# A change to a kernel

A Trainium2 kernel in raw Bass. Each change is traced through the code before it is run; then its result is given, and at the end why.

## The inputs

From the reference program:

~~~python
kernel_name = 'mk_adj_resnorm_d1_adj_r2_10e70f'
_drawn_inputs = setup_inputs
def setup_inputs(seed: int=0):
    np.random.seed(seed)
    _w = jnp.asarray
    def _rec_inputs():
        import jax
        import jax.numpy as jnp
        _gk = jax.random.key(seed)
        x = 7.22e-05 + 1 * jax.random.normal(jax.random.fold_in(_gk, 1), (64, 128, 256), jnp.float32)
        _a = jax.random.bernoulli(jax.random.fold_in(_gk, 2), 0.125, (128, 128))
        _a = jnp.logical_or(_a, jnp.swapaxes(_a, -1, -2))
        _a = jnp.logical_or(_a, jnp.eye(128, dtype=bool))
        _af = _a.astype(jnp.float32)
        _af = _af * jax.random.uniform(jax.random.fold_in(_gk, 3), (128, 128), jnp.float32, 0.05, 0.00390622)
        adj = _af
        return (x, adj)
    x, adj = _rec_inputs()
    def _L0_gnn_setup():
        import jax, jax.numpy as jnp
        import numpy as np
        B, N, D, T = (64, 128, 256, 3)
        def _lin(v, W, b):
            return jnp.einsum('...i,oi->...o', v, W) + b
        key = jax.random.key(seed)
        ks = jax.random.split(key, 12)
        s2 = 1.0 / np.sqrt(2 * D)
        s1 = 1.0 / np.sqrt(D)
        return {'x': jax.random.normal(ks[0], (B, N, D), jnp.float32), 'in_mat': jax.random.uniform(ks[1], (N, N), jnp.float32) / N, 'out_mat': jax.random.uniform(ks[2], (N, N), jnp.float32) / N, 'w3_w': jax.random.normal(ks[3], (D, 2 * D), jnp.float32) * s2, 'w3_b': jnp.zeros((D,), jnp.float32), 'u3_w': jax.random.normal(ks[4], (D, D), jnp.float32) * s1, 'u3_b': jnp.zeros((D,), jnp.float32), 'w4_w': jax.random.normal(ks[5], (D, 2 * D), jnp.float32) * s2, 'w4_b': jnp.zeros((D,), jnp.float32), 'w5_w': jax.random.normal(ks[6], (D, 2 * D), jnp.float32) * s2, 'w5_b': jnp.zeros((D,), jnp.float32), 'u5_w': jax.random.normal(ks[7], (D, D), jnp.float32) * s1, 'u5_b': jnp.zeros((D,), jnp.float32)}
    _L0_gnn_all = _L0_gnn_setup()
    _L0_gnn_in = {k: v for k, v in _L0_gnn_all.items() if k in ('w3_w', 'w3_b', 'u3_w', 'u3_b', 'w4_w', 'w4_b', 'w5_w', 'w5_b', 'u5_w', 'u5_b')}
    del _L0_gnn_all
    return {'x': x, 'adj': adj, 'L0_gnn_w3_w': _L0_gnn_in['w3_w'], 'L0_gnn_w3_b': _L0_gnn_in['w3_b'], 'L0_gnn_u3_w': _L0_gnn_in['u3_w'], 'L0_gnn_u3_b': _L0_gnn_in['u3_b'], 'L0_gnn_w4_w': _L0_gnn_in['w4_w'], 'L0_gnn_w4_b': _L0_gnn_in['w4_b'], 'L0_gnn_w5_w': _L0_gnn_in['w5_w'], 'L0_gnn_w5_b': _L0_gnn_in['w5_b'], 'L0_gnn_u5_w': _L0_gnn_in['u5_w'], 'L0_gnn_u5_b': _L0_gnn_in['u5_b']}
def setup_inputs(seed=0):
    import zlib
    import numpy as np
    out = dict(_drawn_inputs(seed))
    spreads = {'L0_gnn_w3_b': (0.0, 0.442),
     'L0_gnn_u3_b': (0.0, 0.387),
     'L0_gnn_w4_b': (0.0, 0.8),
     'L0_gnn_w5_b': (0.0, 0.1),
     'L0_gnn_u5_b': (0.0, 0.1)}
    factors = {'L0_gnn_w4_w': 3.296}
    for name, (base, spread) in spreads.items():
        noise = np.random.default_rng([zlib.crc32(name.encode()), seed]).standard_normal(out[name].shape)
        drawn = base * np.exp(spread * noise) if base else spread * noise
        out[name] = jnp.asarray(drawn.astype(out[name].dtype))
    for name, factor in factors.items():
        out[name] = (out[name] * factor).astype(out[name].dtype)
    return out
~~~

## The kernel

This version passes the check below. Parts that the changes do not touch are left out, as marked.

~~~python
from contextlib import ExitStack
import concourse.bass as bass
from concourse import mybir
F32 = mybir.dt.float32
F32R = mybir.dt.float32r
# ... lines 6 to 12 stand in the diff
    B, N, D = x.shape
    ROWS = 512
    GB = ROWS // N
    C = D // P
# ... lines 17 to 28 stand in the diff
    ctx = ExitStack()
    with ctx:
        def sb(name, shape, dt=F32):
            return ctx.enter_context(nc.sbuf_tensor(name, shape, dt))
        def ps(name):
            return ctx.enter_context(nc.psum_tensor(name, [P, 2, ROWS], F32))
        def sem(name):
            return ctx.enter_context(nc.semaphore(name))
        ident = sb("ident", [P, P])
        neg_half = sb("neg_half", [P, GB])
        wide = [sb(f"wide{k}", [P, C, 2 * D]) for k in range(3)]
        square = [sb(f"square{k}", [P, C, D]) for k in range(2)]
        wsum = [sb(f"wsum{k}", [P, C, D]) for k in range(3)]
        adj_in = sb("adj_in", [P, N])
        bias_rows = sb("bias_rows", [5 * C, P])
        bias_in = sb("bias_in", [P, 5, C])
        bias = sb("bias", [P, 3, C])
        wt_hi = [sb(f"wt_hi{k}", [P, C, D], F32R) for k in range(5)]
        wt_lo = [sb(f"wt_lo{k}", [P, C, D], F32R) for k in range(5)]
# ... lines 48 to 69 stand in the diff
        rh = sb("rh", [P, C, ROWS])
# ... lines 71 to 77 stand in the diff
            return t[:, :, h * HALF:(h + 1) * HALF]
        def by_chunk(bank):
            return bank.rearrange("p (c r) -> p c r", c=C)
        def by_batch(bank):
            return bank.rearrange("p (b d) -> p b d", b=HB)
        w_loaded = [sem(f"w_loaded{k}") for k in range(5)]
        adj_loaded, bias_loaded = sem("adj_loaded"), sem("bias_loaded")
        ident_zero, ident_ready, neg_half_ready = sem("ident_zero"), sem("ident_ready"), sem("neg_half_ready")
        adjT_ready = sem("adjT_ready")
        wsum_ready, bias_ready = sem("wsum_ready"), sem("bias_ready")
# ... lines 88 to 100 stand in the diff
        neg_mean_ready = [sem(f"neg_mean_ready{q}") for q in range(SLOTS)]
# ... lines 102 to 107 stand in the diff
        a_hi_ready = sem("a_hi_ready")
        a_lo_ready = sem("a_lo_ready")
        u_ready = sem("u_ready")
        u_copied = sem("u_copied")
        rpre_ready = sem("rpre_ready")
        rsum_ready = sem("rsum_ready")
        r_ready = sem("r_ready")
        zpre_ready = sem("zpre_ready")
        z_ready = sem("z_ready")
        rh_ready = sem("rh_ready")
        rh_hi_ready = sem("rh_hi_ready")
        rh_lo_ready = sem("rh_lo_ready")
        vpre_ready = sem("vpre_ready")
        v_ready = sem("v_ready")
# ... lines 122 to 183 stand in the diff
                nc.tensor.matmul(dst, lhs_lo, rhs_hi, start=first, stop=False, skip_group_check=True)
                nc.tensor.matmul(dst, lhs_hi, rhs_lo, start=False, stop=False, skip_group_check=True)
                return nc.tensor.matmul(dst, lhs_hi, rhs_hi, start=False, stop=last, skip_group_check=True)
            def dense(dst, k, oc, hi, lo, start, stop):
                for kc in range(C):
                    cols = slice(oc * P, (oc + 1) * P)
# ... lines 190 to 220 stand in the diff
                pe.wait_ge(hT_hi_ready, C * frames(i, j))
# ... lines 222 to 249 stand in the diff
                    dense(ps_uz, W3, oc, aT_hi, aT_lo, False, True).then_inc(zpre_ready, 1)
# ... lines 251 to 260 stand in the diff
                pe.wait_ge(rh_hi_ready, C * frames(i, j))
                pe.wait_ge(rh_lo_ready, C * frames(i, j))
                for oc in range(C):
                    dense(ps_v, U5, oc, rh_hi, rh_lo, False, True).then_inc(vpre_ready, 1)
            def transpose_weight(k):
                if k in (U3, U5):
                    pe.wait_ge(w_loaded[k], DMA)
                    src = square[k - U3]
                else:
                    pe.wait_ge(wsum_ready, (W4, W3, W5).index(k) + 1)
                    src = wsum[k]
                dst = wt_bank[k].rearrange("p (c o) -> p c o", c=C)
                for kc in range(C):
                    for oc in range(C):
                        done = nc.tensor.transpose(dst[:, kc, oc * P:(oc + 1) * P],
                                                   src[:, oc, kc * P:(kc + 1) * P], ident[:, :])
                done.then_inc(wt_transposed, 1)
# ... lines 278 to 284 stand in the diff
                transpose_weight(U3)
                pe.wait_ge(adjT_ready, 1)
                aggregate(0, 0)
                transpose_weight(W4)
                weight_ready(U3)
                u_product(0, 0)
                pe.wait_ge(bias_loaded, 5 * DMA)
                nc.tensor.transpose(bias_bank, bias_rows[:, :],
                                    ident[0:5 * C, 0:5 * C]).then_inc(bias_transposed, 1)
# ... lines 294 to 300 stand in the diff
                transpose_weight(U5)
# ... lines 302 to 341 stand in the diff
            def h_high(i, j, c):
                if j < SLOTS:
                    act.wait_ge(xT_ready[j], i + 1)
                else:
                    act.wait_ge(h_ready, C * frames(i, j - SLOTS) - 1 + c)
                nc.scalar.copy(hT_hi[:, c, :], h_of(j)[:, c, :]).then_inc(hT_hi_ready, 1)
            def copy_u(i, j):
                for oc in range(C):
                    act.wait_ge(u_ready, C * frames(i, j) - 1 + oc)
                    nc.scalar.copy(u_sb[:, oc, :], ps_uz[:, oc, :]).then_inc(u_copied, 1)
            def tanh_v(i, j):
                for oc in range(C):
                    act.wait_ge(vpre_ready, C * frames(i, j) - 1 + oc)
                    nc.scalar.activation(ps_v[:, oc, :], ps_v[:, oc, :], ACT.Tanh,
# ... lines 356 to 381 stand in the diff
                if following:
                    split_first_half(*following)
            def weight_high(k):
                act.wait_ge(wt_transposed, PREPARED.index(k) + 1)
                nc.scalar.copy(wt_hi[k][:, :, :], wt_bank[k].rearrange("p (c o) -> p c o", c=C))\
                  .then_inc(wt_hi_ready, 1)
            act.dma_start(square[0][:, :, :], u3_w.rearrange("(c p) i -> p c i", p=P)).then_inc(w_loaded[U3], DMA)
            act.dma_start(square[1][:, :, :], u5_w.rearrange("(c p) i -> p c i", p=P)).then_inc(w_loaded[U5], DMA)
            for n, b in enumerate((w3_b, u3_b, w4_b, w5_b, u5_b)):
                act.dma_start(bias_rows[C * n:C * (n + 1), :], b.rearrange("(c p) -> c p", p=P)).then_inc(bias_loaded, DMA)
            act.wait_ge(adj_transposed, 1)
            nc.scalar.copy(adjT[:, :], adj_bank).then_inc(adjT_ready, 1)
            weight_high(U3)
            for c in range(C):
                h_high(0, 0, c)
            for hf in range(2):
                a_high(0, 0, hf)
            weight_high(W4)
            copy_u(0, 0)
            act.wait_ge(bias_transposed, 1)
            nc.scalar.copy(bias_in[:, :, :], bias_bank.rearrange("p (n c) -> p n c", c=C)).then_inc(bias_copied, 1)
            weight_high(W3)
            weight_high(W5)
            weight_high(U5)
# ... lines 406 to 442 stand in the diff
                                        ALU.subtract).then_inc(a_lo_ready, 1)
            def v_minus_h(i, j, c):
                dve.wait_ge(v_ready, C * frames(i, j) - 1 + c)
                nc.vector.tensor_tensor(dz[:, c, :], ps_v[:, c, :], h_of(j)[:, c, :],
# ... lines 447 to 466 stand in the diff
                nc.vector.tensor_tensor(rh_lo[:, c, :], rh[:, c, :], f32(rh_hi[:, c, :]),
                                        ALU.subtract).then_inc(rh_lo_ready, 1)
            def h_low(i, j, c):
# ... lines 470 to 476 stand in the diff
                if before:
                    bi, bj = frame_before(i, j)
                    v_minus_h(bi, bj, 0)
                    times_z(bi, bj, 0)
                    v_minus_h(bi, bj, 1)
                    new_h(bi, bj, 0)
                    times_z(bi, bj, 1)
                add_u(i, j, 0)
                if before:
                    new_h(bi, bj, 1)
                add_u(i, j, 1)
                for c in range(C):
                    if following:
                        h_low(*following, c)
# ... lines 491 to 500 stand in the diff
            def sum_halves(k):
                dve.wait_ge(w_loaded[k], DMA)
                nc.vector.tensor_tensor(wsum[k][:, :, :], wide[k][:, :, 0:D], wide[k][:, :, D:2 * D],
                                        ALU.add).then_inc(wsum_ready, 1)
            def weight_low(k):
                dve.wait_ge(wt_hi_ready, PREPARED.index(k) + 1)
                nc.vector.tensor_tensor(wt_lo[k][:, :, :], wt_bank[k].rearrange("p (c o) -> p c o", c=C),
                                        f32(wt_hi[k][:, :, :]), ALU.subtract).then_inc(wt_lo_ready, 1)
            transpose_x(0, 0)
            weight_low(U3)
            for c in range(C):
                h_low(0, 0, c)
            sum_halves(W4)
            for hf in range(2):
                a_low(0, 0, hf)
            weight_low(W4)
            sum_halves(W3)
            dve.wait_ge(bias_copied, 1)
            for b, (l, r) in ((BZ, (0, 1)), (BR, (2, 1)), (BV, (3, 4))):
                nc.vector.tensor_tensor(bias[:, b, :], bias_in[:, l, :], bias_in[:, r, :],
                                        ALU.add).then_inc(bias_ready, 1)
            weight_low(W3)
            sum_halves(W5)
# ... lines 524 to 586 stand in the diff
    import numpy as np
    import concourse.bacc as bacc
    from concourse.bass_utils import run_bass_kernel_spmd
    nc = bacc.Bacc("TRN2", target_bir_lowering=False, num_devices=1)
    arrays, args = {}, []
# ... lines 592 to 599 left out
~~~

## The check

Each version is built for the chip and then run in the instruction-level simulator with its race detector on. The run must end, and the outputs must be finite and agree with the reference within bounds. A version can fail by a data race, a semaphore race, a deadlock, NaN or inf, wrong values, a read of memory that it has not written, or a refusal by the build. The simulator fills memory that was never written with NaN and refuses most reads of bytes that still belong to an earlier tile.

## Change 1, to the kernel above

~~~diff
--- before.py
+++ after.py
@@ -6,7 +6,7 @@
 ALU = mybir.AluOpType
 ACT = mybir.ActivationFunctionType
 STEPS = 3
-SLOTS = 2
+SLOTS = 4
 P = 128
 EPS = 1e-5
 def build(nc, x, adj, w3_w, w3_b, u3_w, u3_b, w4_w, w4_b, w5_w, w5_b, u5_w, u5_b, out):
@@ -17,12 +17,12 @@
     HB = GB // 2
     HALF = ROWS // 2
     FR = STEPS * SLOTS
-    PAIRS = B // (GB * SLOTS)
+    ROUNDS = B // (GB * SLOTS)
     BLK = 32
     QUADS = P // BLK
     NBLK = ROWS // BLK
     DMA = 16
-    assert N == P and C == 2 and GB == 4 and PAIRS * GB * SLOTS == B
+    assert N == P and C == 2 and GB == 4 and ROUNDS * GB * SLOTS == B
     x_rows = x.rearrange("b n d -> n b d")
     x_blocks = x.rearrange("b n d -> (b n) d").rearrange("(k r) (c q f) -> q r c k f", r=BLK, c=C, f=BLK)
     out_rows = out.rearrange("b n d -> n b d")
@@ -48,22 +48,22 @@
         adjT = sb("adjT", [P, N])
         W3, W4, W5, U3, U5 = range(5)
         BZ, BR, BV = range(3)
-        x_in = [sb(f"x_in{q}", [P, GB, D]) for q in range(SLOTS)]
-        x_blk = [sb(f"x_blk{q}", [P, C, NBLK, BLK]) for q in range(SLOTS)]
         xT = [sb(f"xT{q}", [P, C, ROWS]) for q in range(SLOTS)]
-        x_res = [sb(f"x_res{q}", [P, GB, D]) for q in range(SLOTS)]
-        y = [sb(f"y{q}", [P, GB, D]) for q in range(SLOTS)]
         hT = [sb(f"hT{q}", [P, C, ROWS]) for q in range(SLOTS)]
-        z = [sb(f"z{q}", [P, C, ROWS]) for q in range(SLOTS)]
+        hn = [sb(f"hn{q}", [P, C, GB, P]) for q in range(SLOTS)]
         stats = [sb(f"stats{q}", [P, GB, 6]) for q in range(SLOTS)]
         meanvar = [sb(f"meanvar{q}", [P, GB, 2]) for q in range(SLOTS)]
         var_eps = [sb(f"var_eps{q}", [P, GB]) for q in range(SLOTS)]
         neg_mean = [sb(f"neg_mean{q}", [P, GB]) for q in range(SLOTS)]
         rstd = [sb(f"rstd{q}", [P, GB]) for q in range(SLOTS)]
         shift = [sb(f"shift{q}", [P, GB]) for q in range(SLOTS)]
+        x_in = [sb(f"x_in{k}", [P, GB, D]) for k in range(2)]
+        x_blk = [sb(f"x_blk{k}", [P, C, NBLK, BLK]) for k in range(2)]
+        hb = [sb(f"hb{k}", [P, C, GB, QUADS, BLK]) for k in range(2)]
+        z = [sb(f"z{k}", [P, C, ROWS]) for k in range(2)]
+        y = [sb(f"y{k}", [P, GB, D]) for k in range(2)]
         hT_hi = sb("hT_hi", [P, C, ROWS], F32R)
         hT_lo = sb("hT_lo", [P, C, ROWS], F32R)
-        hn = sb("hn", [P, GB, D])
         aT_hi = sb("aT_hi", [P, C, ROWS], F32R)
         aT_lo = sb("aT_lo", [P, C, ROWS], F32R)
         u_sb = sb("u_sb", [P, C, ROWS])
@@ -71,7 +71,7 @@
         rh_hi = sb("rh_hi", [P, C, ROWS], F32R)
         rh_lo = sb("rh_lo", [P, C, ROWS], F32R)
         dz = sb("dz", [P, C, ROWS])
-        ps_v, ps_uz, ps_a, ps_tr = ps("ps_v"), ps("ps_uz"), ps("ps_a"), ps("ps_tr")
+        ps_v, ps_uz, ps_a, ps_r = ps("ps_v"), ps("ps_uz"), ps("ps_a"), ps("ps_r")
         def f32(t):
             return t.bitcast(F32)
         def half(t, h):
@@ -88,13 +88,12 @@
         bias_transposed, bias_copied = sem("bias_transposed"), sem("bias_copied")
         adj_transposed = sem("adj_transposed")
         wt_transposed, wt_hi_ready, wt_lo_ready = sem("wt_transposed"), sem("wt_hi_ready"), sem("wt_lo_ready")
-        x_loaded = [sem(f"x_loaded{q}") for q in range(SLOTS)]
-        stored = [sem(f"stored{q}") for q in range(SLOTS)]
-        blocks_loaded = [sem(f"blocks_loaded{q}") for q in range(SLOTS)]
+        x_loaded = [sem(f"x_loaded{k}") for k in range(2)]
+        blocks_loaded = [sem(f"blocks_loaded{k}") for k in range(2)]
+        stored = [sem(f"stored{k}") for k in range(2)]
         xT_ready = [sem(f"xT_ready{q}") for q in range(SLOTS)]
-        x_kept = [sem(f"x_kept{q}") for q in range(SLOTS)]
-        h_out = [sem(f"h_out{q}") for q in range(SLOTS)]
-        y_ready = [sem(f"y_ready{q}") for q in range(SLOTS)]
+        xh_ready = [sem(f"xh_ready{q}") for q in range(SLOTS)]
+        moved = [sem(f"moved{q}") for q in range(SLOTS)]
         stats_ready = [sem(f"stats_ready{q}") for q in range(SLOTS)]
         meanvar_ready = [sem(f"meanvar_ready{q}") for q in range(SLOTS)]
         var_eps_ready = [sem(f"var_eps_ready{q}") for q in range(SLOTS)]
@@ -102,6 +101,8 @@
         rstd_ready = [sem(f"rstd_ready{q}") for q in range(SLOTS)]
         shift_ready = [sem(f"shift_ready{q}") for q in range(SLOTS)]
         normed = [sem(f"normed{q}") for q in range(SLOTS)]
+        hb_ready = sem("hb_ready")
+        y_transposed = sem("y_transposed")
         hT_hi_ready = sem("hT_hi_ready")
         hT_lo_ready = sem("hT_lo_ready")
         a_ready = sem("a_ready")
@@ -122,62 +123,88 @@
         d_ready = sem("d_ready")
         zd_ready = sem("zd_ready")
         h_ready = sem("h_ready")
-        h_transposed = sem("h_transposed")
-        hn_ready = sem("hn_ready")
-        LATER = FR - SLOTS
         pool_passed, dve_passed = sem("pool_passed"), sem("dve_passed")
         def frames(i, j):
             return FR * i + (j + 1)
-        def later(i, j):
-            return LATER * i + (j + 1 - SLOTS)
+        def moves(i, j):
+            return QUADS ** 2 * DMA * (STEPS * i + j // SLOTS + 1)
+        def turn(i, q):
+            return SLOTS // 2 * i + (q // 2 + 1)
         def frame_before(i, j):
             return (i, j - 1) if j > 0 else (i - 1, FR - 1)
         def h_of(j):
             return xT[j] if j < SLOTS else hT[j % SLOTS]
         PREPARED = (U3, W4, W3, W5, U5)
-        wt_bank = {U3: ps_tr[:, 0, :], W4: ps_v[:, 0, :], W3: ps_v[:, 1, :], W5: ps_a[:, 0, :], U5: ps_a[:, 1, :]}
-        adj_bank = ps_tr[:, 1, 0:N]
-        bias_bank = ps_tr[:, 1, N:N + 5 * C]
+        wt_bank = {U3: ps_r[:, 0, :], W4: ps_v[:, 0, :], W3: ps_v[:, 1, :], W5: ps_a[:, 0, :], U5: ps_a[:, 1, :]}
+        adj_bank = ps_r[:, 1, 0:N]
+        bias_bank = ps_r[:, 1, N:N + 5 * C]
         block = ctx.enter_context(nc.Block())
         @block.sync
         def _(sp):
             def load_blocks(i, q):
                 for f in range(QUADS):
-                    sp.dma_start(x_blk[q][f * BLK:(f + 1) * BLK, :, :, :],
+                    sp.dma_start(x_blk[q % 2][f * BLK:(f + 1) * BLK, :, :, :],
                                  x_blocks[f, :, :, bass.ds((SLOTS * i + q) * NBLK, NBLK), :])\
-                      .then_inc(blocks_loaded[q], DMA)
+                      .then_inc(blocks_loaded[q % 2], DMA)
+            def load_rows(i, q):
+                sp.dma_start(x_in[q % 2][:, :, :],
+                             x_rows[:, bass.ds((SLOTS * i + q) * GB, GB), :]).then_inc(x_loaded[q % 2], DMA)
+            def load(i, q):
+                oi, oq = (i, q - 2) if q >= 2 else (i - 1, q + 2)
+                sp.wait_ge(xT_ready[oq], oi + 1)
+                load_blocks(i, q)
+                sp.wait_ge(a_ready, 2 * frames(oi, oq))
+                load_rows(i, q)
+            def move(i, j):
+                sp.wait_ge(hb_ready, frames(i, j))
+                for n in range(QUADS):
+                    for f in range(QUADS):
+                        sp.dma_start(hn[j % SLOTS][n * BLK:(n + 1) * BLK, :, :, f * BLK:(f + 1) * BLK],
+                                     hb[j % 2][f * BLK:(f + 1) * BLK, :, :, n, :]).then_inc(moved[j % SLOTS], DMA)
+            def store(i, q):
+                sp.wait_ge(normed[q], GB * (i + 1))
+                sp.dma_start(out_rows[:, bass.ds((SLOTS * i + q) * GB, GB), :],
+                             y[q % 2][:, :, :]).then_inc(stored[q % 2], DMA)
+            def frame(i, j, carry):
+                if j < 2:
+                    load(i, j + 2)
+                if carry and 1 <= j <= SLOTS:
+                    store(i - 1, j - 1)
+                if carry or j > 0:
+                    move(*frame_before(i, j))
+            for k in range(2):
+                sp.sem_inc(stored[k], DMA)
             wide_in = [w3_w, w4_w, w5_w]
             sp.dma_start(adj_in[:, :], adj).then_inc(adj_loaded, DMA)
             load_blocks(0, 0)
-            sp.dma_start(x_in[0][:, :, :], x_rows[:, 0:GB, :]).then_inc(x_loaded[0], DMA)
+            load_rows(0, 0)
             for k in (W4, W3, W5):
                 sp.dma_start(wide[k][:, :, :],
                              wide_in[k].rearrange("(c p) i -> p c i", p=P)).then_inc(w_loaded[k], DMA)
             load_blocks(0, 1)
-            sp.dma_start(x_in[1][:, :, :], x_rows[:, GB:2 * GB, :]).then_inc(x_loaded[1], DMA)
-            def store(i, q):
-                sp.wait_ge(normed[q], GB * (i + 1))
-                sp.dma_start(out_rows[:, bass.ds((SLOTS * i + q) * GB, GB), :],
-                             y[q][:, :, :]).then_inc(stored[q], DMA)
-            def load(i, q):
-                sp.wait_ge(xT_ready[q], i)
-                load_blocks(i, q)
-                sp.wait_ge(x_kept[q], i)
-                sp.wait_ge(a_ready, 2 * frames(i - 1, q))
-                sp.dma_start(x_in[q][:, :, :],
-                             x_rows[:, bass.ds((SLOTS * i + q) * GB, GB), :]).then_inc(x_loaded[q], DMA)
-            load(1, 0)
-            load(1, 1)
-            with sp.Fori(1, PAIRS - 1) as i:
-                store(i - 1, 0)
-                load(i + 1, 0)
-                store(i - 1, 1)
-                load(i + 1, 1)
-            for i in (PAIRS - 2, PAIRS - 1):
-                store(i, 0)
-                store(i, 1)
-            for q in range(SLOTS):
-                sp.wait_ge(stored[q], DMA * PAIRS)
+            load_rows(0, 1)
+            EARLY = SLOTS + 1
+            for j in range(EARLY):
+                frame(0, j, False)
+            with sp.Fori(1, ROUNDS) as i:
+                load(i, 0)
+                load(i, 1)
+                for j in range(EARLY, FR):
+                    frame(i - 1, j, True)
+                for j in range(EARLY):
+                    frame(i, j, True)
+            last = ROUNDS - 1
+            for j in range(EARLY, FR):
+                frame(last, j, True)
+            for q in range(SLOTS - 1):
+                store(last, q)
+            for hf in range(2):
+                part = slice(hf * HB, (hf + 1) * HB)
+                sp.wait_ge(normed[SLOTS - 1], GB * last + HB * (hf + 1))
+                sp.dma_start(out_rows[:, B - GB + hf * HB:B - GB + (hf + 1) * HB, :],
+                             y[1][:, part, :]).then_inc(stored[1], DMA)
+            sp.wait_ge(stored[0], DMA * (SLOTS // 2 * ROUNDS + 1))
+            sp.wait_ge(stored[1], DMA * (SLOTS // 2 * ROUNDS + 2))
         @block.tensor
         def _(pe):
             def product(dst, lhs_hi, lhs_lo, rhs_hi, rhs_lo, first, last):
@@ -190,31 +217,19 @@
                     done = product(dst[:, oc, :], wt_hi[k][:, kc, cols], wt_lo[k][:, kc, cols],
                                    hi[:, kc, :], lo[:, kc, :], start and kc == 0, stop and kc == C - 1)
                 return done
-            def transpose_h(q, signal):
-                for b in range(GB):
-                    bank = by_batch(ps_tr[:, b // HB, :])
-                    for c in range(C):
-                        done = nc.tensor.transpose(bank[:, b % HB, c * P:(c + 1) * P],
-                                                   hT[q][:, c, b * N:(b + 1) * N], ident[:, :])
-                    if b % HB == HB - 1:
-                        done.then_inc(signal, 1)
-            def last_h(i, q, before):
-                pe.wait_ge(h_ready, C * frames(i, FR - SLOTS + q))
-                pe.wait_ge(rh_ready, C * before)
-                transpose_h(q, h_out[q])
             def aggregate(i, j):
-                src = x_in[j] if j < SLOTS else hn
+                q = j % SLOTS
                 if j < SLOTS:
-                    pe.wait_ge(x_loaded[j], DMA * (i + 1))
+                    pe.wait_ge(x_loaded[q % 2], DMA * turn(i, q))
+                else:
+                    pe.wait_ge(moved[q], moves(i, j - SLOTS))
                 for hf in range(2):
-                    if j >= SLOTS:
-                        pe.wait_ge(hn_ready, 2 * later(i, j) - 1 + hf)
                     bank = by_chunk(ps_a[:, hf, :])
                     for bb in range(HB):
                         b = hf * HB + bb
                         for c in range(C):
-                            feats = slice(c * P, (c + 1) * P)
-                            done = nc.tensor.matmul(bank[:, c, bb * N:(bb + 1) * N], src[:, b, feats],
+                            h_nodes = x_in[q % 2][:, b, c * P:(c + 1) * P] if j < SLOTS else hn[q][:, c, b, :]
+                            done = nc.tensor.matmul(bank[:, c, bb * N:(bb + 1) * N], h_nodes,
                                                     adjT[:, :], start=True, stop=True)
                     done.then_inc(a_ready, 1)
             def u_product(i, j):
@@ -222,28 +237,15 @@
                 pe.wait_ge(hT_lo_ready, C * frames(i, j))
                 for oc in range(C):
                     dense(ps_uz, U3, oc, hT_hi, hT_lo, True, True).then_inc(u_ready, 1)
-            def first_half(i, j, carry):
-                if j < SLOTS:
-                    if carry:
-                        last_h(i - 1, j, frames(i, j - 1))
-                    aggregate(i, j)
-                    if carry or j > 0:
-                        pe.wait_ge(z_ready, C * frames(i, j - 1))
-                    u_product(i, j)
-                else:
-                    pe.wait_ge(h_ready, C * frames(i, j - SLOTS))
-                    pe.wait_ge(rh_ready, C * frames(i, j - 1))
-                    transpose_h(j % SLOTS, h_transposed)
-                    pe.wait_ge(z_ready, C * frames(i, j - 1))
-                    u_product(i, j)
-                    aggregate(i, j)
-            def gate_r(i, j, carry):
+            def first_half(i, j):
+                aggregate(i, j)
+                pe.wait_ge(z_ready, C * frames(*frame_before(i, j)))
+                u_product(i, j)
+            def gate_r(i, j):
                 pe.wait_ge(a_hi_ready, 2 * frames(i, j))
                 pe.wait_ge(a_lo_ready, 2 * frames(i, j))
-                if j < SLOTS and carry:
-                    pe.wait_ge(y_ready[j], 2 * i)
-                for oc in range(C):
-                    dense(ps_tr, W4, oc, aT_hi, aT_lo, True, True).then_inc(rpre_ready, 1)
+                for oc in range(C):
+                    dense(ps_r, W4, oc, aT_hi, aT_lo, True, True).then_inc(rpre_ready, 1)
             def gate_z(i, j):
                 for oc in range(C):
                     pe.wait_ge(u_copied, C * frames(i, j) - 1 + oc)
@@ -251,10 +253,10 @@
             def value(i, j, carry):
                 for oc in range(C):
                     if carry or j > 0:
-                        pe.wait_ge(d_ready, C * frames(i, j - 1) - 1 + oc)
+                        pe.wait_ge(d_ready, C * frames(*frame_before(i, j)) - 1 + oc)
                     dense(ps_v, W5, oc, aT_hi, aT_lo, True, False)
             def second_half(i, j, carry):
-                gate_r(i, j, carry)
+                gate_r(i, j)
                 gate_z(i, j)
                 value(i, j, carry)
             def candidate(i, j):
@@ -278,7 +280,7 @@
             def weight_ready(k):
                 pe.wait_ge(wt_hi_ready, PREPARED.index(k) + 1)
                 pe.wait_ge(wt_lo_ready, PREPARED.index(k) + 1)
-            def first_pair():
+            def first_round():
                 pe.wait_ge(ident_ready, 1)
                 pe.wait_ge(adj_loaded, DMA)
                 nc.tensor.transpose(adj_bank, adj_in[:, :], ident[:, :]).then_inc(adj_transposed, 1)
@@ -294,7 +296,7 @@
                 transpose_weight(W3)
                 weight_ready(W4)
                 pe.wait_ge(bias_copied, 1)
-                gate_r(0, 0, False)
+                gate_r(0, 0)
                 transpose_weight(W5)
                 weight_ready(W3)
                 gate_z(0, 0)
@@ -302,40 +304,37 @@
                 weight_ready(W5)
                 value(0, 0, False)
                 weight_ready(U5)
-                first_half(0, 1, False)
+                first_half(0, 1)
                 candidate(0, 0)
                 for j in range(1, FR):
                     second_half(0, j, False)
                     if j < FR - 1:
-                        first_half(0, j + 1, False)
+                        first_half(0, j + 1)
                         candidate(0, j)
-            first_pair()
-            with pe.Fori(1, PAIRS) as i:
-                first_half(i, 0, True)
+            first_round()
+            with pe.Fori(1, ROUNDS) as i:
+                first_half(i, 0)
                 candidate(i - 1, FR - 1)
                 for j in range(FR):
                     second_half(i, j, True)
                     if j < FR - 1:
-                        first_half(i, j + 1, True)
+                        first_half(i, j + 1)
                         candidate(i, j)
-            last = PAIRS - 1
-            last_h(last, 0, frames(last, FR - 1))
+            last, q = ROUNDS - 1, SLOTS - 1
             candidate(last, FR - 1)
-            pe.wait_ge(y_ready[0], 2 * PAIRS)
-            last_h(last, 1, frames(last, FR - 1))
+            for c in range(C):
+                pe.wait_ge(h_ready, C * frames(last, FR - 1) - 1 + c)
+                for b in range(GB):
+                    done = nc.tensor.transpose(by_batch(ps_r[:, b // HB, :])[:, b % HB, c * P:(c + 1) * P],
+                                               hT[q][:, c, b * N:(b + 1) * N], ident[:, :])
+                    if c == C - 1 and b % HB == HB - 1:
+                        done.then_inc(y_transposed, 1)
         @block.scalar
         def _(act):
             def split_first_half(i, j):
-                if j >= SLOTS:
-                    for hf in range(2):
-                        act.wait_ge(h_transposed, 2 * later(i, j) - 1 + hf)
-                        nc.scalar.copy(hn[:, hf * HB:(hf + 1) * HB, :],
-                                       by_batch(ps_tr[:, hf, :])).then_inc(hn_ready, 1)
-                    copy_u(i, j)
                 for hf in range(2):
                     a_high(i, j, hf)
-                if j < SLOTS:
-                    copy_u(i, j)
+                copy_u(i, j)
             def a_high(i, j, hf):
                 act.wait_ge(a_ready, 2 * frames(i, j) - 1 + hf)
                 nc.scalar.copy(half(aT_hi, hf), by_chunk(ps_a[:, hf, :])).then_inc(a_hi_ready, 1)
@@ -356,26 +355,27 @@
                                          bias=bias[:, BV, oc:oc + 1]).then_inc(v_ready, 1)
             def normalise(i, q):
                 act.wait_ge(shift_ready[q], i + 1)
+                act.wait_ge(stored[q % 2], DMA * turn(i, q))
                 for b in range(GB):
-                    nc.scalar.activation(y[q][:, b, :], y[q][:, b, :], ACT.Identity, bias=shift[q][:, b:b + 1],
+                    nc.scalar.activation(y[q % 2][:, b, :].rearrange("p (c f) -> p c f", c=C),
+                                         hn[q][:, :, b, :], ACT.Identity, bias=shift[q][:, b:b + 1],
                                          scale=rstd[q][:, b:b + 1]).then_inc(normed[q], 1)
             def frame(i, j, carry, following):
-                q = j % SLOTS
                 if carry or j > 0:
                     tanh_v(*frame_before(i, j))
-                if carry and j in (SLOTS, SLOTS + 1):
-                    normalise(i - 1, j - SLOTS)
+                if carry and j < SLOTS:
+                    normalise(i - 1, j)
                 for oc in range(C):
                     if following:
                         h_high(*following, oc)
                     act.wait_ge(rsum_ready, C * frames(i, j) - 1 + oc)
-                    nc.scalar.activation(ps_tr[:, oc, :], ps_tr[:, oc, :], ACT.Sigmoid,
+                    nc.scalar.activation(ps_r[:, oc, :], ps_r[:, oc, :], ACT.Sigmoid,
                                          bias=bias[:, BR, oc:oc + 1]).then_inc(r_ready, 1)
                 for oc in range(C):
                     act.wait_ge(zpre_ready, C * frames(i, j) - 1 + oc)
-                    if (carry or j >= SLOTS) and oc == 0:
-                        act.wait_ge(zd_ready, C * frames(i, j - SLOTS))
-                    nc.scalar.activation(z[q][:, oc, :], ps_uz[:, oc, :], ACT.Sigmoid,
+                    if (carry or j >= 2) and oc == 0:
+                        act.wait_ge(zd_ready, C * frames(i, j - 2))
+                    nc.scalar.activation(z[j % 2][:, oc, :], ps_uz[:, oc, :], ACT.Sigmoid,
                                          bias=bias[:, BZ, oc:oc + 1]).then_inc(z_ready, 1)
                     act.wait_ge(rh_ready, C * frames(i, j) - 1 + oc)
                     nc.scalar.copy(rh_hi[:, oc, :], rh[:, oc, :]).then_inc(rh_hi_ready, 1)
@@ -406,37 +406,44 @@
             act.wait_ge(bias_ready, 3)
             for j in range(FR - 1):
                 frame(0, j, False, (0, j + 1))
-            with act.Fori(1, PAIRS) as i:
+            with act.Fori(1, ROUNDS) as i:
                 frame(i - 1, FR - 1, False, (i, 0))
                 for j in range(FR - 1):
                     frame(i, j, True, (i, j + 1))
-            frame(PAIRS - 1, FR - 1, False, None)
-            tanh_v(PAIRS - 1, FR - 1)
-            for q in range(SLOTS):
-                normalise(PAIRS - 1, q)
+            last = ROUNDS - 1
+            frame(last, FR - 1, False, None)
+            normalise(last, 0)
+            tanh_v(last, FR - 1)
+            normalise(last, 1)
+            normalise(last, 2)
+            q = SLOTS - 1
+            act.wait_ge(stored[1], DMA * turn(last, q))
+            for hf in range(2):
+                act.wait_ge(shift_ready[q], last + 1 + hf)
+                for b in range(hf * HB, (hf + 1) * HB):
+                    nc.scalar.activation(y[1][:, b, :], by_batch(ps_r[:, hf, :])[:, b % HB, :], ACT.Identity,
+                                         bias=shift[q][:, b:b + 1], scale=rstd[q][:, b:b + 1]).then_inc(normed[q], 1)
         @block.vector
         def _(dve):
-            def residual(i, q, carry):
-                dve.wait_ge(x_kept[q], i + 1)
-                if carry:
-                    dve.wait_ge(stored[q], DMA * i)
-                for hf in range(2):
-                    dve.wait_ge(h_out[q], 2 * i + hf + 1)
-                    part = slice(hf * HB, (hf + 1) * HB)
-                    nc.vector.tensor_tensor(y[q][:, part, :], by_batch(ps_tr[:, hf, :]), x_res[q][:, part, :],
-                                            ALU.add).then_inc(y_ready[q], 1)
             def statistics(i, q):
-                dve.wait_ge(y_ready[q], 2 * (i + 1))
+                dve.wait_ge(moved[q], moves(i, FR - SLOTS + q))
                 for b in range(GB):
-                    nc.vector.bn_stats(stats[q][:, b, :], y[q][:, b, :]).then_inc(stats_ready[q], 1)
+                    nc.vector.bn_stats(stats[q][:, b, :], hn[q][:, :, b, :]).then_inc(stats_ready[q], 1)
                 dve.wait_ge(stats_ready[q], GB * (i + 1))
                 dve.sem_inc(dve_passed, 1)
                 for b in range(GB):
                     nc.vector.bn_aggr(meanvar[q][:, b, :], stats[q][:, b, :]).then_inc(meanvar_ready[q], 1)
             def transpose_x(i, q):
-                dve.wait_ge(blocks_loaded[q], QUADS * DMA * (i + 1))
+                dve.wait_ge(blocks_loaded[q % 2], QUADS * DMA * turn(i, q))
                 nc.vector.transpose(xT[q][:, :, :].rearrange("p c r -> p (c r)"),
-                                    x_blk[q][:, :, :, :].rearrange("p c k f -> p (c k f)")).then_inc(xT_ready[q], 1)
+                                    x_blk[q % 2][:, :, :, :].rearrange("p c k f -> p (c k f)")).then_inc(xT_ready[q], 1)
+            def transpose_blocks(i, j, again):
+                dve.wait_ge(h_ready, C * frames(i, j))
+                if again:
+                    bi, bj = (i, j - 2) if j >= 2 else (i - 1, j - 2 + FR)
+                    dve.wait_ge(moved[bj % SLOTS], moves(bi, bj))
+                nc.vector.transpose(hb[j % 2][:, :, :, :, :].rearrange("p c b n f -> p (c b n f)"),
+                                    hT[j % SLOTS][:, :, :].rearrange("p c r -> p (c r)")).then_inc(hb_ready, 1)
             def a_low(i, j, hf):
                 dve.wait_ge(a_hi_ready, 2 * frames(i, j) - 1 + hf)
                 nc.vector.tensor_tensor(half(aT_lo, hf), by_chunk(ps_a[:, hf, :]), f32(half(aT_hi, hf)),
@@ -447,20 +454,24 @@
                                         ALU.subtract).then_inc(d_ready, 1)
             def times_z(i, j, c):
                 dve.wait_ge(d_ready, C * frames(i, j) - 1 + c)
-                nc.vector.tensor_tensor(dz[:, c, :], dz[:, c, :], z[j % SLOTS][:, c, :],
+                nc.vector.tensor_tensor(dz[:, c, :], dz[:, c, :], z[j % 2][:, c, :],
                                         ALU.mult).then_inc(zd_ready, 1)
             def new_h(i, j, c):
                 dve.wait_ge(zd_ready, C * frames(i, j) - 1 + c)
-                nc.vector.tensor_tensor(hT[j % SLOTS][:, c, :], dz[:, c, :], h_of(j)[:, c, :],
+                base = h_of(j)
+                if j >= FR - SLOTS:
+                    base = xT[j % SLOTS]
+                    dve.wait_ge(xh_ready[j % SLOTS], i + 1)
+                nc.vector.tensor_tensor(hT[j % SLOTS][:, c, :], dz[:, c, :], base[:, c, :],
                                         ALU.add).then_inc(h_ready, 1)
             def add_u(i, j, c):
                 dve.wait_ge(rpre_ready, C * frames(i, j) - 1 + c)
                 dve.wait_ge(u_copied, C * frames(i, j) - 1 + c)
-                nc.vector.tensor_tensor(ps_tr[:, c, :], ps_tr[:, c, :], u_sb[:, c, :],
+                nc.vector.tensor_tensor(ps_r[:, c, :], ps_r[:, c, :], u_sb[:, c, :],
                                         ALU.add).then_inc(rsum_ready, 1)
             def times_r(i, j, c):
                 dve.wait_ge(r_ready, C * frames(i, j) - 1 + c)
-                nc.vector.tensor_tensor(rh[:, c, :], ps_tr[:, c, :], h_of(j)[:, c, :],
+                nc.vector.tensor_tensor(rh[:, c, :], ps_r[:, c, :], h_of(j)[:, c, :],
                                         ALU.mult).then_inc(rh_ready, 1)
             def rh_low(i, j, c):
                 dve.wait_ge(rh_hi_ready, C * frames(i, j) - 1 + c)
@@ -470,7 +481,7 @@
                 dve.wait_ge(hT_hi_ready, C * frames(i, j) - 1 + c)
                 nc.vector.tensor_tensor(hT_lo[:, c, :], h_of(j)[:, c, :], f32(hT_hi[:, c, :]),
                                         ALU.subtract).then_inc(hT_lo_ready, 1)
-            def frame(i, j, carry, following, output, output_carry):
+            def frame(i, j, carry, following):
                 before = carry or j > 0
                 if following and following[1] < SLOTS:
                     transpose_x(*following)
@@ -491,10 +502,12 @@
                     times_r(i, j, c)
                 rh_low(i, j, 0)
                 rh_low(i, j, 1)
-                if carry and j in (1, 2):
-                    statistics(i - 1, j - 1)
-                if output:
-                    residual(*output, output_carry)
+                if before:
+                    transpose_blocks(bi, bj, carry or bj >= 2)
+                if j == FR - 1:
+                    statistics(i, 0)
+                elif carry and j < SLOTS - 1:
+                    statistics(i - 1, j + 1)
                 if following:
                     for hf in range(2):
                         a_low(*following, hf)
@@ -524,63 +537,69 @@
             weight_low(W5)
             weight_low(U5)
             for j in range(FR - 1):
-                frame(0, j, False, (0, j + 1), None, False)
-            with dve.Fori(1, PAIRS) as i:
-                frame(i - 1, FR - 1, False, (i, 0), (i - 1, 0), True)
+                frame(0, j, False, (0, j + 1))
+            with dve.Fori(1, ROUNDS) as i:
+                frame(i - 1, FR - 1, True, (i, 0))
                 for j in range(FR - 1):
-                    frame(i, j, True, (i, j + 1), (i - 1, 1) if j == 0 else None, True)
-            frame(PAIRS - 1, FR - 1, False, None, None, False)
-            last = PAIRS - 1
-            residual(last, 0, True)
+                    frame(i, j, True, (i, j + 1))
+            last = ROUNDS - 1
+            frame(last, FR - 1, True, None)
+            statistics(last, 1)
             v_minus_h(last, FR - 1, 0)
             times_z(last, FR - 1, 0)
+            new_h(last, FR - 1, 0)
             v_minus_h(last, FR - 1, 1)
-            new_h(last, FR - 1, 0)
             times_z(last, FR - 1, 1)
             new_h(last, FR - 1, 1)
-            statistics(last, 0)
-            residual(last, 1, True)
-            statistics(last, 1)
+            statistics(last, 2)
+            q = SLOTS - 1
+            for hf in range(2):
+                dve.wait_ge(y_transposed, hf + 1)
+                for b in range(hf * HB, (hf + 1) * HB):
+                    nc.vector.bn_stats(stats[q][:, b, :],
+                                       by_batch(ps_r[:, hf, :])[:, b % HB, :]).then_inc(stats_ready[q], 1)
+                dve.wait_ge(stats_ready[q], GB * last + HB * (hf + 1))
+                for b in range(hf * HB, (hf + 1) * HB):
+                    nc.vector.bn_aggr(meanvar[q][:, b, :], stats[q][:, b, :]).then_inc(meanvar_ready[q], 1)
         @block.gpsimd
         def _(pool):
-            def keep_x(i, q, carry):
-                pool.wait_ge(x_loaded[q], DMA * (i + 1))
-                if carry:
-                    pool.wait_ge(y_ready[q], 2 * i)
-                if carry:
+            def add_x(i, q):
+                pool.wait_ge(h_ready, C * frames(i, FR - 2 * SLOTS + q))
+                nc.gpsimd.tensor_tensor(xT[q][:, :, :], xT[q][:, :, :], hT[q][:, :, :],
+                                        ALU.add).then_inc(xh_ready[q], 1)
+            def scale_and_shift(i, q, part=slice(0, GB), nth=1, in_loop=True):
+                pool.wait_ge(meanvar_ready[q], GB * i + part.stop)
+                if in_loop:
                     pool.sem_inc(pool_passed, 1)
-                nc.gpsimd.tensor_copy(x_res[q][:, :, :], x_in[q][:, :, :]).then_inc(x_kept[q], 1)
-            def scale_and_shift(i, q):
-                pool.wait_ge(meanvar_ready[q], GB * (i + 1))
-                pool.sem_inc(pool_passed, 1)
-                nc.gpsimd.tensor_scalar(var_eps[q][:, :], meanvar[q][:, :, 1], EPS, None,
+                nc.gpsimd.tensor_scalar(var_eps[q][:, part], meanvar[q][:, part, 1], EPS, None,
                                         ALU.add).then_inc(var_eps_ready[q], 1)
-                nc.gpsimd.tensor_scalar(neg_mean[q][:, :], meanvar[q][:, :, 0], -1.0, None,
+                nc.gpsimd.tensor_scalar(neg_mean[q][:, part], meanvar[q][:, part, 0], -1.0, None,
                                         ALU.mult).then_inc(neg_mean_ready[q], 1)
-                pool.wait_ge(var_eps_ready[q], i + 1)
-                nc.gpsimd.tensor_tensor(rstd[q][:, :], var_eps[q][:, :], neg_half[:, :],
+                pool.wait_ge(var_eps_ready[q], i + nth)
+                nc.gpsimd.tensor_tensor(rstd[q][:, part], var_eps[q][:, part], neg_half[:, part],
                                         ALU.pow).then_inc(rstd_ready[q], 1)
-                pool.wait_ge(rstd_ready[q], i + 1)
-                pool.wait_ge(neg_mean_ready[q], i + 1)
-                nc.gpsimd.tensor_tensor(shift[q][:, :], neg_mean[q][:, :], rstd[q][:, :],
+                pool.wait_ge(rstd_ready[q], i + nth)
+                pool.wait_ge(neg_mean_ready[q], i + nth)
+                nc.gpsimd.tensor_tensor(shift[q][:, part], neg_mean[q][:, part], rstd[q][:, part],
                                         ALU.mult).then_inc(shift_ready[q], 1)
-            def pair(i, carry):
-                for q in range(SLOTS):
-                    if carry:
-                        scale_and_shift(i - 1, q)
-                for q in range(SLOTS):
-                    keep_x(i, q, carry)
             nc.gpsimd.memset(ident[:, :], 0.0).then_inc(ident_zero, 1)
             pool.wait_ge(ident_zero, 1)
             nc.gpsimd.affine_select(out=ident[:, :], in_=ident[:, :], compare_op=ALU.not_equal, fill=1.0,
                                     base=0, pattern=[[-1, P]], channel_multiplier=1).then_inc(ident_ready, 1)
             nc.gpsimd.memset(neg_half[:, :], -0.5).then_inc(neg_half_ready, 1)
             pool.wait_ge(neg_half_ready, 1)
-            pair(0, False)
-            with pool.Fori(1, PAIRS) as i:
-                pair(i, True)
-            scale_and_shift(PAIRS - 1, 0)
-            scale_and_shift(PAIRS - 1, 1)
+            for q in range(SLOTS):
+                add_x(0, q)
+            with pool.Fori(1, ROUNDS) as i:
+                for q in range(SLOTS):
+                    scale_and_shift(i - 1, q)
+                for q in range(SLOTS):
+                    add_x(i, q)
+            last = ROUNDS - 1
+            for q in range(SLOTS - 1):
+                scale_and_shift(last, q, in_loop=False)
+            for hf in range(2):
+                scale_and_shift(last, SLOTS - 1, slice(hf * HB, (hf + 1) * HB), hf + 1, in_loop=False)
 _INS = ["x", "adj", "L0_gnn_w3_w", "L0_gnn_w3_b", "L0_gnn_u3_w", "L0_gnn_u3_b", "L0_gnn_w4_w", "L0_gnn_w4_b",
         "L0_gnn_w5_w", "L0_gnn_w5_b", "L0_gnn_u5_w", "L0_gnn_u5_b"]
 def kernel(**inputs):
~~~

### Trace

1. Hunks in order.
- `SLOTS` 2→4: FR=12, `ROUNDS`=64/16=4.
- Buffers: `xT`, `hT`, `hn` and the statistics tiles are per slot; `x_in`, `x_blk`, `hb`, `z`, `y` have two copies; `x_res` goes; `ps_tr` becomes `ps_r`.
- Semaphores: `x_loaded`, `blocks_loaded`, `stored` ×2; new `xh_ready`, `moved`, `hb_ready`, `y_transposed`; new helpers `moves`, `turn`.
- SP: `load`, `move` (16 DMAs `hb`→`hn`), `store`, a new loop, `stored` pre-incremented.
- PE: `transpose_h` and `last_h` go, taking waits on `h_ready`, `rh_ready`, `y_ready`; `aggregate` reads `hn[q]`; final transposes into `ps_r`.
- ACT: `hn` copies go; `normalise` reads `hn[q]`, writes `y[q % 2]`.
- DVE: `residual` goes; `statistics` reads `hn[q]`; new `transpose_blocks`; `new_h` adds `xT` at the last step.
- Pool: `add_x` replaces `keep_x`; `scale_and_shift` gains parts.

2. Space per partition. Each [P,2,512] fp32 tile is 4 KiB. `xT`, `hT`, `hn`: 48 KiB; five double buffers: 40; nine single tiles (`hT_hi/lo`, `aT_hi/lo`, `u_sb`, `rh`, `rh_hi/lo`, `dz`): 36; weights 12+4+6+20=42; small tiles about 3. Total about 169 KiB. The Trainium skill (SBUF — State Buffer) gives about 208 KiB usable, so it fits.

3. Load counts. Per parity the loads run (0,0),(0,2),(1,0),(1,2); `turn` gives 1,2,3,4. Does `load(1,0)` overwrite early? It takes (oi,oq)=(0,2), waits `xT_ready[2]`≥1 before the blocks and `a_ready`≥2·frames(0,2)=6 before the rows. Both readers of the previous content are done, so at most one load group per semaphore is in flight.

4. SP order and deadlock. Prologue j=0..4: load(0,2); load(0,3), move(0,0); moves (0,1)..(0,3). Trip i=1: load(1,0), load(1,1), moves (0,4)..(0,10), then frame(1,0): load(1,2), move(0,11). Can `load(1,2)` block what it needs? It needs `xT_ready[0]`≥2 and aggregate(1,0). DVE runs `transpose_x(1,0)` at the head of frame(0,11); the preceding `transpose_blocks(0,9)` needs move(0,7), already issued. PE's aggregate(0,11) also needs move(0,7). `statistics(0,0)` needs move(0,8), issued. `load(1,3)` needs `transpose_x(1,1)` in DVE frame(1,0), ahead of `statistics(0,1)`, which needs move(0,9). DVE frame(1,2) runs `statistics(0,3)`, needing move(0,11), issued before `load(1,3)`. No cycle forms. In the last round moves stop at (3,10); slot 3 uses the PE transposes.

5. `moved` counts. One move adds 16·16=256; three per slot per round; `moves(i,j)`=256·(3i+j//4+1), maximum 3072. Could a wait be met by a mix of two moves? The Trainium skill (DMA: Bandwidth & Descriptors) warns that two transfers in flight on one semaphore allow it. move(i,j+4) needs `transpose_blocks(i,j+4)`, behind `transpose_blocks(i,j+2)`, which waited for the full count of move(i,j). The groups never overlap.

6. Layout. `hT` is [f_quad·32+f, (c,b,n_quad,n)]; the 32×32 block transpose gives `hb`[f_quad·32+n, c,b,n_quad,f]. The move takes partitions f·32.., index n, into `hn` partitions n·32.., columns f·32..: `hn`[node,c,b,feature]. `hn[q][:, c, b, :]` is a correct stationary operand of 128×128.

7. Reuse of `hb` and `hn`. `hb[j%2]`: `again` waits move(j−2); (0,0) and (0,1) are first uses, and (1,0) waits (0,10). Does move(i,j) overwrite `hn[q]` under a reader? aggregate(i,j) precedes frame j's `h_ready` by dataflow. For move(i+1,q) the readers are `statistics(i,q)` and `normalise(i,q)`. ACT runs `normalise(i,q)` in frame(i+1,q), before `tanh_v(i+1,q)`; `v_ready` leads to `h_ready`, `hb_ready` and the move. In addition `store(i,q)` waits `normed[q]` on SP in frame j=q+1 just before `move(i+1,q)`, which settles it directly.

8. `y` and `stored`. With the initial 16, `normalise(0,0)` needs 16·turn=16, met at once; (0,2) needs 32, the store of (0,0); (1,0) needs 48. Each whole store waits `normed`, which follows the wait for the previous store, so their increments are serial. Final values: parity 0 has 8 stores plus 1, 16·9; parity 1 has 7 whole, 2 halves, plus 1, 16·10. Both match. The ACT wait 16·turn(3,3)=128 is the initial 16 plus 7 stores, and the halves come only later.

9. `add_x`. It waits `h_ready` of frame 4+q and adds `hT[q]` into `xT[q]`. The last readers of the old `xT[q]` are in frame q, four frames before. `hT[q]` is rewritten only by `new_h(8+q)`, which waits `xh_ready`. Then h3+x = dz+(x+h2), while `v_minus_h` still reads `hT`: the value holds. `transpose_x(i+1,q)` sits at the head of DVE frame q−1 (frame 11 for q=0). It must follow `new_h(i,8+q)`, run in frame 9+q. For q=3 that is frame(i+1,0) against frame(i+1,2); for q=0 frame 9 against 11, with `transpose_blocks` waiting `h_ready` between them.

10. `ps_r` after the removed waits. `gate_r(j)` waits `a_lo_ready`; DVE's `a_low(j)` follows `rh_low(j−1)`, which waited `rh_hi_ready`, itself behind `rh_ready`. `times_r(j−1)` is complete. The final transposes follow `candidate`, which waits `rh_lo_ready`. DVE's `bn_stats` on bank hf waits `y_transposed`; ACT reads bank hf after `shift_ready`=4+hf, which follows those `bn_stats`. ACT on bank 0 overlaps only DVE on bank 1. `ps_a`: aggregate(j+1) follows `gate_r(j)`, which waited both copies out.

11. `hT_hi`, `u_sb`, `z`. `h_high(j+1)` follows `copy_u(j)` on ACT, which waited `u_ready`. `h_low` waits `hT_hi_ready`. `copy_u(j+1)` follows the sigmoids that waited `rsum_ready`. `z[j%2]` waits `zd_ready` of j−2; frames(1,−2)=11 is frame (0,10), the same parity. ACT's frame(i−1,11,False) still takes the wait because j≥2.

12. Epilogue counts. `stats_ready[3]` 12+2, 12+4; `meanvar_ready[3]` 14, 16; `var_eps_ready[3]` 4, 5; `normed[3]` 14, 16. All agree.

13. The new `bn_stats` operand. It was a contiguous 256-element row; it is now `hn[q][:, :, b, :]`, shape [128,2,128] with a step of 512 between the two runs, while the output stays six values in `stats[q][:, b, :]`. Is a two-run input folded into one record of six, or is one record per run expected? The Trainium skill does not say. As an access pattern it is legal: partitions come from dim 0, later steps stay within the row, and it names exactly the 256 features of batch b. Read element by element it gives the intended mean and variance. A builder that demanded twelve outputs would refuse it; nothing printed shows such a check. The step stays open as a risk.

14. Forecast. No race, count mismatch or cycle was found. The riskiest new memory access is the move into `hn[q]` over data `normalise` reads, closed by `sp.wait_ge(normed[q], GB * (i + 1))` before the move. The largest residual risk is the `bn_stats` operand of step 13, which would show as a build refusal. On the printed lines the version is expected to pass.

Verdict before the run: it passes the check (chance of passing: 58 in 100).

### Result

The version passed the check.

## Why change 1 passed

A near version failed with a data race:

~~~text
PsumBankConflict: PSUM bank conflict (core 0): Activation READ(ps_v) and the earlier PE WRITE(ps_v) both use PSUM bank 0, partitions 0-31, and nothing orders them: the earlier instruction is PE instruction #3292 and engine Activation is only synchronized with PE instructions through #3286.
Prior Instruction I-2785 :  PE Matmult out=[dt.float32@ps_v_set+256:[[1024, 128], [1, 256]]] in=[dt.float32r@rh_hi_set+768:[[1024, 128], [1, 256]], dt.float32r@wt_hi4_set+256:[[512, 128], [1, 128]]] start_tensor_calc=False stop_tensor_calc=True tile_size=(128, 128) tile_position=(0, 0) 
[cut]
~~~

From that version to this one (the hunks that bear on the fault; one other is left out):

~~~diff
--- before.py
+++ after.py
@@ -321,23 +321,13 @@
                         first_half(i, j + 1)
                         candidate(i, j)
-            last = ROUNDS - 1
-            pe.wait_ge(rh_hi_ready, C * frames(last, FR - 1))
-            pe.wait_ge(rh_lo_ready, C * frames(last, FR - 1))
-            for hf in range(2):
-                for oc in range(C):
-                    cols = slice(oc * P, (oc + 1) * P)
-                    for kc in range(C):
-                        done = product(half(ps_v, hf)[:, oc, :], wt_hi[U5][:, kc, cols], wt_lo[U5][:, kc, cols],
-                                       half(rh_hi, hf)[:, kc, :], half(rh_lo, hf)[:, kc, :], False, kc == C - 1)
-                done.then_inc(vpre_ready, 1)
-            for hf in range(2):
-                pe.wait_ge(h_ready, C * frames(last, FR - 1) - 1 + hf)
-                bank = by_batch(ps_r[:, hf, :])
-                for bb in range(HB):
-                    b = hf * HB + bb
-                    for c in range(C):
-                        done = nc.tensor.transpose(bank[:, bb, c * P:(c + 1) * P],
-                                                   hT[SLOTS - 1][:, c, b * N:(b + 1) * N], ident[:, :])
-                done.then_inc(y_transposed, 1)
+            last, q = ROUNDS - 1, SLOTS - 1
+            candidate(last, FR - 1)
+            for c in range(C):
+                pe.wait_ge(h_ready, C * frames(last, FR - 1) - 1 + c)
+                for b in range(GB):
+                    done = nc.tensor.transpose(by_batch(ps_r[:, b // HB, :])[:, b % HB, c * P:(c + 1) * P],
+                                               hT[q][:, c, b * N:(b + 1) * N], ident[:, :])
+                    if c == C - 1 and b % HB == HB - 1:
+                        done.then_inc(y_transposed, 1)
         @block.scalar
         def _(act):
@@ -424,9 +414,5 @@
             frame(last, FR - 1, False, None)
             normalise(last, 0)
-            for hf in range(2):
-                act.wait_ge(vpre_ready, C * frames(last, FR - 1) - 1 + hf)
-                for oc in range(C):
-                    v = half(ps_v, hf)[:, oc, :]
-                    nc.scalar.activation(v, v, ACT.Tanh, bias=bias[:, BV, oc:oc + 1]).then_inc(v_ready, 1)
+            tanh_v(last, FR - 1)
             normalise(last, 1)
             normalise(last, 2)
~~~

The tightest place is the epilogue, where ScalarE and VectorE work on a PSUM tile while TensorE still writes it. `ps_v` is `[P, 2, ROWS]` fp32, so `ps_v[:, oc, :]` is 2 KiB per partition: one bank per `oc`. The Trainium skill (PSUM — Partial Sum Buffer) states the rule: two engines must be kept apart by bank and quadrant, even on disjoint columns.

This version ends with `candidate(last, FR - 1)`, where `dense(ps_v, U5, oc, rh_hi, rh_lo, False, True).then_inc(vpre_ready, 1)` finishes bank `oc` before signalling. `tanh_v` waits for 95+oc and touches only that bank.

The near version looped over `half(ps_v, hf)[:, oc, :]` and signalled per `hf`, so each half wrote both banks. I-2785 writes `ps_v_set+256`, 256 columns: half 1 of bank 0. It lies 6 PE instructions (#3286 to #3292) past the half-0 signal, which matches 2 `kc` × 3 matmuls. The message cuts the reading instruction, but the only ScalarE read of bank 0 of `ps_v` that waits for just that signal is the half-0 Tanh. The columns differ, but the bank is shared.

The final transposes keep the rule: `y_transposed` rises only at `c == C - 1 and b % HB == HB - 1`, after a bank's last write.

The trace in hindsight. No single step decided it. Step 10 closed the `ps_r` epilogue by bank, but no step checked `ps_v` in the epilogue, where the near version failed.



Step 5 is false in "three per slot per round" for slot 3 of the last round: it gets two moves, peaking at 2816; 3072 holds for slots 0 to 2.

Step 13's doubt is settled for the build and simulator: the two-run `bn_stats` input is accepted with correct values. The chip is not run.

To carry over. When a loop tail is reshaped so that another engine starts on part of a PSUM tile early, check that each signal follows TensorE's last write to that whole bank, or that TensorE's later writes to the bank wait for the reader; a split by columns within a bank does not separate the engines.
